# Weight loading and hi/lo splitting reordered into four column parts, with the pipeline's first two groups rescheduled

A Trainium2 kernel in raw Bass, reviewed for correctness before it was run.

## The reference

~~~python
import numpy as np
import jax
import jax.numpy as jnp
def _softmax(x, axis=-1):
    return jax.nn.softmax(x, axis=axis)
def _gelu(x):
    return jax.nn.gelu(x, approximate=True)
def _silu(x):
    return jax.nn.silu(x)
def _sigmoid(x):
    return jax.nn.sigmoid(x)
def _layernorm(x, axis=-1, eps=1e-05):
    m = jnp.mean(x, axis=axis, keepdims=True)
    v = jnp.var(x, axis=axis, keepdims=True)
    return (x - m) / jnp.sqrt(v + eps)
def _scatter_add(tgt, idx, src, axis=0):
    return tgt.at[idx].add(src)
def _segment_sum(src, seg, n):
    return jax.ops.segment_sum(src, seg, n)
kernel_name = 'mk_adj_preln_d1_adj_r2_506873'
def setup_inputs(seed: int=0):
    np.random.seed(seed)
    _w = jnp.asarray
    def _rec_inputs():
        import jax
        import jax.numpy as jnp
        _gk = jax.random.key(seed)
        x = -0.000125 + 0.9999 * jax.random.normal(jax.random.fold_in(_gk, 1), (64, 128, 512), jnp.float32)
        _w = (1.0 + jnp.arange(128, dtype=jnp.float32)) ** (-0.5)
        _w = _w / _w.mean()
        _pij = jnp.clip(0.03125 * _w[:, None] * _w[None, :], 0.0, 1.0)
        _a = jax.random.uniform(jax.random.fold_in(_gk, 2), (128, 128)) < _pij
        adj = _a.astype(jnp.int32)
        return (x, adj)
    x, adj = _rec_inputs()
    def _L0_gnn_setup():
        import jax, jax.numpy as jnp
        import numpy as np
        B, N, E, H = (64, 256, 512, 16)
        DH = E // H
        key = jax.random.key(seed)
        ks = jax.random.split(key, 5)
        x = jax.random.normal(ks[0], (B, N, E), dtype=jnp.float32)
        Wqkv = jax.random.normal(ks[1], (E, 3 * E), dtype=jnp.float32) * 0.02
        bqkv = jnp.zeros((3 * E,), dtype=jnp.float32)
        Wproj = jax.random.normal(ks[2], (E, E), dtype=jnp.float32) * 0.02
        bproj = jnp.zeros((E,), dtype=jnp.float32)
        adj = jax.random.randint(ks[3], (N, N), 0, 2, dtype=jnp.int32)
        return {'x': x, 'Wqkv': Wqkv, 'bqkv': bqkv, 'Wproj': Wproj, 'bproj': bproj, 'adj': adj}
    _L0_gnn_all = _L0_gnn_setup()
    _L0_gnn_in = {k: v for k, v in _L0_gnn_all.items() if k in ('Wqkv', 'bqkv', 'Wproj', 'bproj')}
    del _L0_gnn_all
    return {'x': x, 'adj': adj, 'L0_gnn_Wqkv': _L0_gnn_in['Wqkv'], 'L0_gnn_bqkv': _L0_gnn_in['bqkv'], 'L0_gnn_Wproj': _L0_gnn_in['Wproj'], 'L0_gnn_bproj': _L0_gnn_in['bproj']}
def reference(x, adj, L0_gnn_Wqkv, L0_gnn_bqkv, L0_gnn_Wproj, L0_gnn_bproj):
    import jax
    import jax.numpy as jnp
    def _L0_gnn_ref(x, Wqkv, bqkv, Wproj, bproj, adj):
        import jax, jax.numpy as jnp
        import numpy as np
        B, N, E, H = (64, 256, 512, 16)
        DH = E // H
        b, n, e = x.shape
        h, dh = (H, e // H)
        qkv = (x @ Wqkv + bqkv).reshape(b, n, 3, h, dh)
        qkv = jnp.transpose(qkv, (2, 0, 3, 1, 4))
        q, k, v = (qkv[0], qkv[1], qkv[2])
        mask = adj + jnp.eye(n, dtype=adj.dtype) > 0
        scale = 1.0 / jnp.sqrt(jnp.asarray(dh, dtype=x.dtype))
        scores = jnp.einsum('bhnd,bhmd->bhnm', q, k) * scale
        scores = jnp.where(mask[None, None], scores, jnp.finfo(scores.dtype).min)
        attn = jax.nn.softmax(scores, axis=-1)
        y = jnp.einsum('bhnm,bhmd->bhnd', attn, v)
        y = jnp.transpose(y, (0, 2, 1, 3)).reshape(b, n, e)
        return y @ Wproj + bproj
    h = jnp.maximum(_layernorm(x, axis=-1), 0.0)
    x = x + _L0_gnn_ref(h, L0_gnn_Wqkv, L0_gnn_bqkv, L0_gnn_Wproj, L0_gnn_bproj, adj)
    return x
_drawn_inputs = setup_inputs
def setup_inputs(seed=0):
    import zlib
    import numpy as np
    out = dict(_drawn_inputs(seed))
    spreads = {'L0_gnn_bqkv': (0.0, 0.1), 'L0_gnn_bproj': (0.0, 0.1)}
    factors = {}
    for name, (base, spread) in spreads.items():
        noise = np.random.default_rng([zlib.crc32(name.encode()), seed]).standard_normal(out[name].shape)
        drawn = base * np.exp(spread * noise) if base else spread * noise
        out[name] = jnp.asarray(drawn.astype(out[name].dtype))
    for name, factor in factors.items():
        out[name] = (out[name] * factor).astype(out[name].dtype)
    return out
~~~

## The kernel before

This version passed the check below.

~~~python
from contextlib import ExitStack
import concourse.bass as bass
from concourse import mybir
F32 = mybir.dt.float32
F32R = mybir.dt.float32r
I32 = mybir.dt.int32
ALU = mybir.AluOpType
ACT = mybir.ActivationFunctionType
AX_X = mybir.AxisListType.X
P = 128
HEADS = 16
EPS = 1e-5
MASKED = -(2.0 ** 126)
GROUP = 4
QUADRANT = 32
UNROLL = 2
def wait(engine, semaphore, value):
    if isinstance(value, int) and value <= 0:
        return
    engine.wait_ge(semaphore, value)
def graph_attention_block(nc, x, adj, w_qkv, b_qk_columns, b_v, w_proj, b_proj, out):
    BATCHES, N, E = x.shape
    GROUPS = BATCHES // GROUP
    CHUNKS = E // P
    HPC = HEADS // CHUNKS
    DH = E // HEADS
    SCALE = float(DH) ** -0.5
    assert N == P and DH == QUADRANT and CHUNKS == GROUP and GROUPS % UNROLL == 0
    with ExitStack() as ctx:
        def sb(name, shape, dt=F32):
            return ctx.enter_context(nc.sbuf_tensor(name, shape, dt))
        def bank(name):
            return ctx.enter_context(nc.psum_tensor(name, [P, 512], F32))
        def sem(name):
            return ctx.enter_context(nc.semaphore(name))
        wqkv_hi = sb("wqkv_hi", [P, CHUNKS, 3 * E], F32R)
        wqkv_lo = sb("wqkv_lo", [P, CHUNKS, 3 * E], F32R)
        wproj_hi = sb("wproj_hi", [P, CHUNKS, E], F32R)
        wproj_lo = sb("wproj_lo", [P, CHUNKS, E], F32R)
        bqk = sb("bqk", [P, 2 * CHUNKS])
        bv_rows = sb("bv_rows", [P, E])
        bproj_rows = sb("bproj_rows", [P, E])
        identity = sb("identity", [P, P])
        mask_bias = sb("mask_bias", [P, P])
        minus_half = sb("minus_half", [P, 1])
        x_in = sb("x_in", [P, 2, E])
        stats = sb("stats", [P, 6])
        mean_var = sb("mean_var", [P, 2, 2])
        var_eps = sb("var_eps", [P, 2, 1])
        rstd = sb("rstd", [P, 2, 1])
        normed = sb("normed", [P, E])
        ht_hi = sb("ht_hi", [P, 2, CHUNKS, GROUP * N], F32R)
        ht_lo = sb("ht_lo", [P, 2, CHUNKS, GROUP * N], F32R)
        qt_hi = sb("qt_hi", [P, 2, CHUNKS, GROUP * N], F32R)
        qt_lo = sb("qt_lo", [P, 2, CHUNKS, GROUP * N], F32R)
        kt = sb("kt", [P, 2, CHUNKS, GROUP * N])
        v = sb("v", [P, 2 * GROUP, E])
        kdiag_hi = sb("kdiag_hi", [P, CHUNKS, HPC * N], F32R)
        kdiag_lo = sb("kdiag_lo", [P, CHUNKS, HPC * N], F32R)
        probs = sb("probs", [P, CHUNKS, HPC * N])
        row_max = sb("row_max", [P, HEADS])
        neg_max = sb("neg_max", [P, HEADS])
        row_sum = sb("row_sum", [P, HEADS])
        inv_sum = sb("inv_sum", [P, HEADS])
        pt = sb("pt", [P, 2, HPC * N])
        yt_hi = sb("yt_hi", [P, CHUNKS, N], F32R)
        yt_lo = sb("yt_lo", [P, CHUNKS, N], F32R)
        residual = sb("residual", [P, 2, E])
        ps_scores = [bank("ps_scores0"), bank("ps_scores1")]
        ps_pt = [bank("ps_pt0"), bank("ps_pt1")]
        ps_qk = bank("ps_qk")
        ps_vo = bank("ps_vo")
        ps_ht = bank("ps_ht")
        ps_yt = bank("ps_yt")
        x_loaded = [sem("x_loaded0"), sem("x_loaded1")]
        res_loaded = [sem("res_loaded0"), sem("res_loaded1")]
        stored = [sem("stored0"), sem("stored1")]
        consts_loaded = sem("consts_loaded")
        wqkv_loaded = sem("wqkv_loaded")
        wproj_loaded = sem("wproj_loaded")
        zeroed = sem("zeroed")
        identity_ready = sem("identity_ready")
        mask_step = sem("mask_step")
        w_hi_ready = sem("w_hi_ready")
        wqkv_ready = sem("wqkv_ready")
        wproj_ready = sem("wproj_ready")
        stats_ready = sem("stats_ready")
        moments_ready = sem("moments_ready")
        eps_added = sem("eps_added")
        rstd_ready = sem("rstd_ready")
        normed_ready = sem("normed_ready")
        ht_in_psum = sem("ht_in_psum")
        ht_hi_ready = sem("ht_hi_ready")
        ht_ready = sem("ht_ready")
        k_in_psum = sem("k_in_psum")
        kt_ready = sem("kt_ready")
        q_in_psum = sem("q_in_psum")
        q_hi_ready = sem("q_hi_ready")
        q_ready = sem("q_ready")
        v_in_psum = sem("v_in_psum")
        v_ready = sem("v_ready")
        kdiag_hi_ready = sem("kdiag_hi_ready")
        kdiag_ready = sem("kdiag_ready")
        scores_in_psum = sem("scores_in_psum")
        scores_masked = sem("scores_masked")
        max_ready = sem("max_ready")
        neg_max_ready = sem("neg_max_ready")
        exp_ready = sem("exp_ready")
        inv_sum_ready = sem("inv_sum_ready")
        probs_ready = sem("probs_ready")
        pt_in_psum = sem("pt_in_psum")
        pt_ready = sem("pt_ready")
        pv_done = sem("pv_done")
        yt_hi_ready = sem("yt_hi_ready")
        yt_ready = sem("yt_ready")
        proj_in_psum = sem("proj_in_psum")
        res_biased = sem("res_biased")
        out_ready = sem("out_ready")
        def wqkv_stage(k):
            flat = kt if k < 2 else v
            flat = flat[:, :, :, :].rearrange("p a c n -> p (a c n)") if k < 2 else flat[:, :, :].rearrange("p b e -> p (b e)")
            return flat[:, (k % 2) * 3 * E:(k % 2 + 1) * 3 * E]
        wproj_stage = probs
        adj_int = pt[:, 0, 0:P].bitcast(I32)
        def by_head(tile):
            return tile.rearrange("p (h n) -> p h n", h=HPC)
        def pipeline(engine, step):
            first, last = 3, GROUPS - 1
            turns = (last - first + 1) // UNROLL
            for i in range(first):
                for t in range(GROUP):
                    step(i, t, i % 2, i < GROUPS, 1 <= i, 2 <= i, i == 2 and t == 0)
            with engine.Fori(first, first + turns * UNROLL, UNROLL) as base:
                for u in range(UNROLL):
                    for t in range(GROUP):
                        step(base + u, t, (first + u) % 2, True, True, True, False)
            for i in range(first + turns * UNROLL, GROUPS + 2):
                for t in range(GROUP):
                    step(i, t, i % 2, i < GROUPS, i <= GROUPS, True, False)
        def has_next(i, t):
            return not isinstance(i, int) or 0 <= 4 * (i - 2) + t + 1 < BATCHES
        block = ctx.enter_context(nc.Block())
        @block.sync
        def _(sp):
            def load_x(f, slot, uses):
                wait(sp, normed_ready, f - 1)
                sp.dma_start(x_in[:, slot, :], x[bass.ds(f, 1)].rearrange("b n e -> (b n) e")).then_inc(x_loaded[slot], 16)
            def store(b, slot):
                sp.wait_ge(out_ready, b + 1)
                sp.dma_start(out[bass.ds(b, 1)].rearrange("b n e -> (b n) e"), residual[:, slot, :]).then_inc(stored[slot], 16)
            load_x(0, 0, 0)
            load_x(1, 1, 0)
            sp.dma_start(adj_int, adj).then_inc(consts_loaded, 16)
            sp.dma_start(bqk[:, :], b_qk_columns).then_inc(consts_loaded, 16)
            sp.dma_start(bv_rows[:, :], b_v.to_broadcast([P, E])).then_inc(consts_loaded, 16)
            sp.dma_start(bproj_rows[:, :], b_proj.to_broadcast([P, E])).then_inc(consts_loaded, 16)
            for k in range(CHUNKS):
                sp.dma_start(wqkv_stage(k), w_qkv[k * P:(k + 1) * P, :]).then_inc(wqkv_loaded, 16)
            sp.dma_start(wproj_stage[:, :, :], w_proj.rearrange("(k p) n -> p k n", p=P)).then_inc(wproj_loaded, 16)
            def step(i, t, par, front, middle, attention, opening):
                slot = t % 2
                if front and not (isinstance(i, int) and i == 0 and t < 2):
                    load_x(4 * i + t, slot, 0)
                if attention:
                    a = 4 * (i - 2) + t
                    earlier = isinstance(i, int) and i == 2 and t < 2
                    if not earlier:
                        store(a - 2, slot)
                        sp.wait_ge(stored[slot], 16 * (2 * (i - 2) + t // 2))
                    sp.dma_start(residual[:, slot, :], x[bass.ds(a, 1)].rearrange("b n e -> (b n) e")).then_inc(res_loaded[slot], 16)
            pipeline(sp, step)
            for b in (BATCHES - 2, BATCHES - 1):
                store(b, b % 2)
            for slot in range(2):
                sp.wait_ge(stored[slot], 16 * (BATCHES // 2))
        @block.gpsimd
        def _(pool):
            nc.gpsimd.memset(identity[:, :], 0.0).then_inc(zeroed, 1)
            nc.gpsimd.memset(minus_half[:, :], -0.5).then_inc(zeroed, 1)
            pool.wait_ge(zeroed, 2)
            nc.gpsimd.affine_select(out=identity[:, :], in_=identity[:, :], compare_op=ALU.not_equal, fill=1.0, base=0,
                                    pattern=[[-1, P]], channel_multiplier=1).then_inc(identity_ready, 1)
            nc.gpsimd.memset(kdiag_hi[:, :, :].bitcast(F32), 0.0).then_inc(zeroed, 1)
            nc.gpsimd.memset(kdiag_lo[:, :, :].bitcast(F32), 0.0).then_inc(zeroed, 1)
            def inverse_std(f, slot):
                pool.wait_ge(eps_added, f + 1)
                nc.gpsimd.tensor_tensor(rstd[:, slot, :], var_eps[:, slot, :], minus_half[:, :], ALU.pow).then_inc(rstd_ready, 1)
            def normalise_probs(a, c):
                pool.wait_ge(inv_sum_ready, 4 * a + c + 1)
                heads = slice(HPC * c, HPC * (c + 1))
                nc.gpsimd.tensor_tensor(by_head(probs[:, c, :]), by_head(probs[:, c, :]),
                                        inv_sum[:, heads].unsqueeze(2).to_broadcast([P, HPC, N]),
                                        ALU.mult).then_inc(probs_ready, 1)
            def step(i, t, par, front, middle, attention, opening):
                a = 4 * (i - 2) + t
                if attention:
                    slot = t % 2
                    pool.wait_ge(res_loaded[slot], 16 * (2 * (i - 2) + t // 2 + 1))
                    pool.wait_ge(consts_loaded, 64)
                    nc.gpsimd.tensor_tensor(residual[:, slot, :], residual[:, slot, :], bproj_rows[:, :],
                                            ALU.add).then_inc(res_biased, 1)
                    normalise_probs(a, 0)
                if front:
                    inverse_std(4 * i + t, t % 2)
                if attention:
                    normalise_probs(a, 1)
                    normalise_probs(a, 2)
                    normalise_probs(a, 3)
            pipeline(pool, step)
        @block.scalar
        def _(act):
            act.wait_ge(wqkv_loaded, 16 * CHUNKS)
            for k in range(CHUNKS):
                nc.scalar.activation(wqkv_hi[:, k, :], wqkv_stage(k), ACT.Copy).then_inc(w_hi_ready, 1)
            act.wait_ge(wproj_loaded, 16)
            nc.scalar.activation(wproj_hi[:, :, :], wproj_stage[:, :, :], ACT.Copy).then_inc(w_hi_ready, 1)
            act.wait_ge(consts_loaded, 64)
            def exp_chunk(a, c):
                act.wait_ge(neg_max_ready, 4 * a + c + 1)
                for h in range(HPC * c, HPC * (c + 1)):
                    tile = probs[:, c, N * (h % HPC):N * (h % HPC + 1)]
                    last = nc.scalar.activation(tile, tile, ACT.Exp, bias=neg_max[:, h:h + 1], accum_out=row_sum[:, h:h + 1])
                last.then_inc(exp_ready, 1)
            def pt_chunk(a, c):
                act.wait_ge(pt_in_psum, 4 * a + c + 1)
                wait(act, pv_done, 4 * a + c - 1)
                nc.scalar.activation(pt[:, c % 2, :], ps_pt[c % 2][:, :], ACT.Copy).then_inc(pt_ready, 1)
            def step(i, t, par, front, middle, attention, opening):
                f, m, a = 4 * i + t, 4 * (i - 1) + t, 4 * (i - 2) + t
                if attention:
                    exp_chunk(a, 0)
                if middle:
                    act.wait_ge(k_in_psum, m + 1)
                    wait(act, kdiag_ready, 16 * (i - 2))
                    nc.scalar.activation(kt[:, 1 - par, t, :], ps_qk[:, :], ACT.Identity,
                                         bias=bqk[:, CHUNKS + t:CHUNKS + t + 1]).then_inc(kt_ready, 1)
                if attention:
                    exp_chunk(a, 1)
                    exp_chunk(a, 2)
                    exp_chunk(a, 3)
                    pt_chunk(a, 0)
                if middle:
                    act.wait_ge(q_in_psum, m + 1)
                    wait(act, scores_in_psum, 16 * (i - 2))
                    nc.scalar.activation(qt_hi[:, 1 - par, t, :], ps_qk[:, :], ACT.Identity,
                                         bias=bqk[:, t:t + 1]).then_inc(q_hi_ready, 1)
                if attention:
                    pt_chunk(a, 1)
                    pt_chunk(a, 2)
                    pt_chunk(a, 3)
                if front:
                    act.wait_ge(ht_in_psum, f + 1)
                    wait(act, v_in_psum, 4 * (i - 1))
                    nc.scalar.activation(ht_hi[:, par, :, N * t:N * (t + 1)], ps_ht[:, :].rearrange("p (k n) -> p k n", k=CHUNKS),
                                         ACT.Relu).then_inc(ht_hi_ready, 1)
                if attention:
                    act.wait_ge(pv_done, 4 * (a + 1))
                    wait(act, proj_in_psum, a)
                    nc.scalar.activation(yt_hi[:, :, :], ps_yt[:, :].rearrange("p (c n) -> p c n", c=CHUNKS),
                                         ACT.Copy).then_inc(yt_hi_ready, 1)
            pipeline(act, step)
        @block.vector
        def _(dve):
            def row_stats(slot, loads):
                dve.wait_ge(x_loaded[slot], 16 * loads)
                nc.vector.bn_stats(stats[:, :], x_in[:, slot, :]).then_inc(stats_ready, 1)
            def moments(f, slot):
                nc.vector.bn_aggr(mean_var[:, slot, :], stats[:, :]).then_inc(moments_ready, 1)
                dve.wait_ge(moments_ready, f + 1)
                nc.vector.tensor_scalar(var_eps[:, slot, :], mean_var[:, slot, 1:2], EPS, None, ALU.add).then_inc(eps_added, 1)
            def normalise(f, slot):
                dve.wait_ge(rstd_ready, f + 1)
                wait(dve, ht_in_psum, f)
                nc.vector.tensor_scalar(normed[:, :], x_in[:, slot, :], mean_var[:, slot, 0:1], rstd[:, slot, :],
                                        ALU.subtract, ALU.mult).then_inc(normed_ready, 1)
            def split_qkv():
                for k in range(CHUNKS):
                    dve.wait_ge(w_hi_ready, k + 1)
                    last = nc.vector.tensor_tensor(wqkv_lo[:, k, :], wqkv_stage(k), wqkv_hi[:, k, :].bitcast(F32), ALU.subtract)
                last.then_inc(wqkv_ready, 1)
            def split_proj():
                dve.wait_ge(w_hi_ready, CHUNKS + 1)
                nc.vector.tensor_tensor(wproj_lo[:, :, :], wproj_stage[:, :, :], wproj_hi[:, :, :].bitcast(F32),
                                        ALU.subtract).then_inc(wproj_ready, 1)
            def make_mask():
                dve.wait_ge(consts_loaded, 64)
                dve.wait_ge(identity_ready, 1)
                nc.vector.tensor_tensor(mask_bias[:, :], adj_int, identity[:, :], ALU.add).then_inc(mask_step, 1)
                dve.wait_ge(mask_step, 1)
                nc.vector.tensor_scalar(mask_bias[:, :], mask_bias[:, :], 0.0, None, ALU.is_gt).then_inc(mask_step, 1)
                dve.wait_ge(mask_step, 2)
                nc.vector.tensor_scalar(mask_bias[:, :], mask_bias[:, :], 1.0, -MASKED, ALU.subtract, ALU.mult).then_inc(mask_step, 1)
                dve.wait_ge(mask_step, 3)
            def masked_max(a, c):
                dve.wait_ge(scores_in_psum, 4 * a + c + 1)
                wait(dve, pt_in_psum, 4 * a + c - 3)
                nc.vector.scalar_tensor_tensor(out=by_head(probs[:, c, :]), in0=by_head(ps_scores[c % 2][:, :]), scalar=SCALE,
                                               in1=mask_bias[:, :].unsqueeze(1).to_broadcast([P, HPC, N]),
                                               op0=ALU.mult, op1=ALU.add).then_inc(scores_masked, 1)
                heads = slice(HPC * c, HPC * (c + 1))
                dve.wait_ge(scores_masked, 4 * a + c + 1)
                nc.vector.tensor_reduce(row_max[:, heads], by_head(probs[:, c, :]), AX_X, ALU.max).then_inc(max_ready, 1)
                dve.wait_ge(max_ready, 4 * a + c + 1)
                nc.vector.tensor_scalar(neg_max[:, heads], row_max[:, heads], -1.0, None, ALU.mult).then_inc(neg_max_ready, 1)
            def invert_sum(a, c):
                heads = slice(HPC * c, HPC * (c + 1))
                dve.wait_ge(exp_ready, 4 * a + c + 1)
                nc.vector.reciprocal(inv_sum[:, heads], row_sum[:, heads]).then_inc(inv_sum_ready, 1)
            def step(i, t, par, front, middle, attention, opening):
                f, m, a = 4 * i + t, 4 * (i - 1) + t, 4 * (i - 2) + t
                if attention:
                    masked_max(a, 0)
                if front:
                    row_stats(t % 2, 2 * i + t // 2 + 1)
                if attention:
                    masked_max(a, 1)
                if front:
                    dve.wait_ge(stats_ready, f + 1)
                if attention:
                    invert_sum(a, 0)
                if front:
                    moments(f, t % 2)
                if attention:
                    masked_max(a, 2)
                    invert_sum(a, 1)
                    masked_max(a, 3)
                    invert_sum(a, 2)
                if has_next(i, t):
                    nxt, npar, nt = (a + 1, par if t < 3 else 1 - par, (t + 1) % GROUP)
                    dve.wait_ge(kt_ready, group_steps(i, t))
                    if attention:
                        dve.wait_ge(scores_in_psum, 4 * (a + 1))
                    dve.wait_ge(zeroed, 4)
                    for j in range(HPC):
                        rows = slice(QUADRANT * j, QUADRANT * (j + 1))
                        nc.vector.tensor_copy(kdiag_hi[rows, :, N * j:N * (j + 1)],
                                              kt[rows, npar, :, N * nt:N * (nt + 1)]).then_inc(kdiag_hi_ready, 1)
                if attention and not opening:
                    add_residual(a - 1, (t - 1) % 2)
                if has_next(i, t):
                    for j in range(HPC):
                        rows = slice(QUADRANT * j, QUADRANT * (j + 1))
                        dve.wait_ge(kdiag_hi_ready, 4 * nxt + j + 1)
                        nc.vector.tensor_tensor(kdiag_lo[rows, :, N * j:N * (j + 1)], kt[rows, npar, :, N * nt:N * (nt + 1)],
                                                kdiag_hi[rows, :, N * j:N * (j + 1)].bitcast(F32),
                                                ALU.subtract).then_inc(kdiag_ready, 1)
                if attention:
                    invert_sum(a, 3)
                if front:
                    normalise(f, t % 2)
                if middle:
                    dve.wait_ge(q_hi_ready, m + 1)
                    nc.vector.scalar_tensor_tensor(out=qt_lo[:, 1 - par, t, :], in0=ps_qk[:, :], scalar=bqk[:, t:t + 1],
                                                   in1=qt_hi[:, 1 - par, t, :].bitcast(F32),
                                                   op0=ALU.add, op1=ALU.subtract).then_inc(q_ready, 1)
                    dve.wait_ge(v_in_psum, m + 1)
                    wait(dve, pv_done, 16 * (i - 2))
                    nc.vector.tensor_tensor(v[:, GROUP * (1 - par) + t, :], ps_vo[:, :], bv_rows[:, :], ALU.add).then_inc(v_ready, 1)
                if front:
                    dve.wait_ge(ht_hi_ready, f + 1)
                    nc.vector.scalar_tensor_tensor(out=ht_lo[:, par, :, N * t:N * (t + 1)],
                                                   in0=ps_ht[:, :].rearrange("p (k n) -> p k n", k=CHUNKS), scalar=0.0,
                                                   in1=ht_hi[:, par, :, N * t:N * (t + 1)].bitcast(F32),
                                                   op0=ALU.max, op1=ALU.subtract).then_inc(ht_ready, 1)
                if attention:
                    dve.wait_ge(yt_hi_ready, a + 1)
                    nc.vector.tensor_tensor(yt_lo[:, :, :], ps_yt[:, :].rearrange("p (c n) -> p c n", c=CHUNKS),
                                            yt_hi[:, :, :].bitcast(F32), ALU.subtract).then_inc(yt_ready, 1)
                if isinstance(i, int) and i == 0 and t == 0:
                    make_mask()
                    split_qkv()
                    split_proj()
            def group_steps(i, t):
                return 4 * (i - 1) if t < GROUP - 1 else 4 * i
            def add_residual(b, slot):
                dve.wait_ge(proj_in_psum, b + 1)
                dve.wait_ge(res_biased, b + 1)
                nc.vector.tensor_tensor(residual[:, slot, :], ps_vo[:, :], residual[:, slot, :], ALU.add).then_inc(out_ready, 1)
            pipeline(dve, step)
            add_residual(BATCHES - 1, (BATCHES - 1) % 2)
        @block.tensor
        def _(pe):
            pe.wait_ge(identity_ready, 1)
            def three_passes(out_tile, stationary, moving, ks, first, last):
                (s_hi, s_lo), (m_hi, m_lo) = stationary, moving
                for k in ks:
                    for n, (s, m) in enumerate(((s_hi, m_hi), (s_hi, m_lo), (s_lo, m_hi))):
                        done = nc.tensor.matmul(out_tile, s(k), m(k), start=(first and k == ks[0] and n == 0),
                                                stop=(last and k == ks[-1] and n == 2))
                return done
            def projection(out_tile, stationary, moving, half):
                ks = list(range(CHUNKS // 2)) if half == 0 else list(range(CHUNKS // 2, CHUNKS))
                return three_passes(out_tile, stationary, moving, ks, half == 0, half == 1)
            def parts(hi, lo, at):
                return (lambda k: at(hi, k)), (lambda k: at(lo, k))
            def qk_half(i, t, par, offset, half):
                return projection(ps_qk[:, :],
                                  parts(wqkv_hi, wqkv_lo, lambda w, k: w[:, k, offset + P * t:offset + P * (t + 1)]),
                                  parts(ht_hi, ht_lo, lambda h, k: h[:, 1 - par, k, :]), half)
            def k_half(i, t, par, half):
                m = 4 * (i - 1) + t
                if half == 0:
                    if t == 0:
                        pe.wait_ge(wqkv_ready, 1)
                        pe.wait_ge(ht_ready, 4 * i)
                    wait(pe, q_ready, m)
                done = qk_half(i, t, par, E, half)
                if half == 1:
                    done.then_inc(k_in_psum, 1)
            def q_half(i, t, par, half):
                m = 4 * (i - 1) + t
                if half == 0:
                    pe.wait_ge(kt_ready, m + 1)
                done = qk_half(i, t, par, 0, half)
                if half == 1:
                    done.then_inc(q_in_psum, 1)
            def v_half(i, t, par, half, after_projection):
                if half == 0 and after_projection:
                    pe.wait_ge(out_ready, 4 * (i - 2) + t)
                elif half == 0:
                    wait(pe, v_ready, 4 * (i - 1) + t)
                done = projection(ps_vo[:, :],
                                  parts(ht_hi, ht_lo, lambda h, k: h[:, 1 - par, k, N * t:N * (t + 1)]),
                                  parts(wqkv_hi, wqkv_lo, lambda w, k: w[:, k, 2 * E:3 * E]), half)
                if half == 1:
                    done.then_inc(v_in_psum, 1)
            def proj_half(b, vs, half):
                if half == 0:
                    pe.wait_ge(wproj_ready, 1)
                    pe.wait_ge(yt_ready, b + 1)
                    pe.wait_ge(v_ready, vs)
                done = projection(ps_vo[:, :], parts(yt_hi, yt_lo, lambda y, k: y[:, k, :]),
                                  parts(wproj_hi, wproj_lo, lambda w, k: w[:, k, :]), half)
                if half == 1:
                    done.then_inc(proj_in_psum, 1)
            def scores(i, t, par, c):
                a = 4 * (i - 2) + t
                if c == 0:
                    pe.wait_ge(kdiag_ready, 4 * (a + 1))
                    if t == 0:
                        pe.wait_ge(q_ready, 4 * (i - 1))
                wait(pe, scores_masked, 4 * a + c - 1)
                three_passes(ps_scores[c % 2][:, :],
                             parts(qt_hi, qt_lo, lambda q, _: q[:, par, c, N * t:N * (t + 1)]),
                             parts(kdiag_hi, kdiag_lo, lambda k, _: k[:, c, :]), [0], True, True).then_inc(scores_in_psum, 1)
            def transpose_probs(a, c):
                pe.wait_ge(probs_ready, 4 * a + c + 1)
                wait(pe, pt_ready, 4 * a + c - 1)
                for j in range(HPC):
                    last = nc.tensor.transpose(ps_pt[c % 2][:, N * j:N * (j + 1)], probs[:, c, N * j:N * (j + 1)], identity[:, :])
                last.then_inc(pt_in_psum, 1)
            def pv(i, t, par, c):
                a = 4 * (i - 2) + t
                if c == 0:
                    pe.wait_ge(v_ready, a + 1)
                    wait(pe, yt_ready, a)
                pe.wait_ge(pt_ready, 4 * a + c + 1)
                for j in range(HPC):
                    h = HPC * c + j
                    last = nc.tensor.matmul(ps_yt[QUADRANT * j:QUADRANT * (j + 1), N * c:N * (c + 1)],
                                            v[:, GROUP * par + t, DH * h:DH * (h + 1)],
                                            pt[:, c % 2, N * j:N * (j + 1)], start=True, stop=True)
                last.then_inc(pv_done, 1)
            def transpose_rows(f):
                pe.wait_ge(normed_ready, f + 1)
                wait(pe, ht_ready, f)
                for k in range(CHUNKS):
                    last = nc.tensor.transpose(ps_ht[:, N * k:N * (k + 1)], normed[:, P * k:P * (k + 1)], identity[:, :])
                last.then_inc(ht_in_psum, 1)
            def step(i, t, par, front, middle, attention, opening):
                f, a = 4 * i + t, 4 * (i - 2) + t
                v_steps = 4 * (i - 1) + t
                if not middle or (isinstance(i, int) and i > GROUPS):
                    v_steps = BATCHES
                if attention:
                    scores(i, t, par, 0)
                if middle:
                    k_half(i, t, par, 0)
                if attention:
                    scores(i, t, par, 1)
                if middle:
                    k_half(i, t, par, 1)
                if attention:
                    scores(i, t, par, 2)
                    if not opening:
                        proj_half(a - 1, v_steps, 0)
                    scores(i, t, par, 3)
                    if not opening:
                        proj_half(a - 1, v_steps, 1)
                if middle:
                    q_half(i, t, par, 0)
                if attention:
                    transpose_probs(a, 0)
                if middle:
                    q_half(i, t, par, 1)
                if attention:
                    transpose_probs(a, 1)
                if middle:
                    v_half(i, t, par, 0, attention and not opening)
                if attention:
                    transpose_probs(a, 2)
                    pv(i, t, par, 0)
                if middle:
                    v_half(i, t, par, 1, attention and not opening)
                if attention:
                    transpose_probs(a, 3)
                    pv(i, t, par, 1)
                if front:
                    transpose_rows(f)
                if attention:
                    pv(i, t, par, 2)
                    pv(i, t, par, 3)
            pipeline(pe, step)
            proj_half(BATCHES - 1, BATCHES, 0)
            proj_half(BATCHES - 1, BATCHES, 1)
def kernel(x, adj, L0_gnn_Wqkv, L0_gnn_bqkv, L0_gnn_Wproj, L0_gnn_bproj):
    import numpy as np
    import concourse.bacc as bacc
    from concourse.bass_utils import run_bass_kernel_spmd
    e = L0_gnn_Wproj.shape[0]
    bqkv = np.asarray(L0_gnn_bqkv)
    arrays = {
        "x": np.ascontiguousarray(x),
        "adj": np.ascontiguousarray(adj),
        "w_qkv": np.ascontiguousarray(L0_gnn_Wqkv),
        "b_qk_columns": np.ascontiguousarray(bqkv[:2 * e].reshape(2 * e // P, P).T),
        "b_v": np.ascontiguousarray(bqkv[2 * e:].reshape(1, e)),
        "w_proj": np.ascontiguousarray(L0_gnn_Wproj),
        "b_proj": np.ascontiguousarray(np.asarray(L0_gnn_bproj).reshape(1, e)),
    }
    nc = bacc.Bacc("TRN2", target_bir_lowering=False, num_devices=1)
    args = [nc.dram_tensor(f"in_{name}", a.shape, mybir.dt.from_np(a.dtype), kind="ExternalInput").ap()
            for name, a in arrays.items()]
    out = nc.dram_tensor("out_0", arrays["x"].shape, F32, kind="ExternalOutput").ap()
    graph_attention_block(nc, *args, out)
    r = run_bass_kernel_spmd(nc, [{f"in_{name}": a for name, a in arrays.items()}], core_ids=[0])
    return r.results[0]["out_0"]
~~~

## The change

The change shortens the start of the kernel. The K, Q, V and projection weights are loaded as four separate DMAs with their own semaphores, staged in halves of `v`, in `kt[:, 1]` and in `probs`, and split into high and low parts just before each is needed. Mask building moves out of the first step, and in the group with no attention work the V projection runs before Q, so the engines overlap from the first batch. In the steady state only `invert_sum(a, 3)` moves, ahead of the `kdiag_lo` subtractions.

~~~diff
--- before.py
+++ after.py
@@ -75,16 +75,14 @@
         x_loaded = [sem("x_loaded0"), sem("x_loaded1")]
         res_loaded = [sem("res_loaded0"), sem("res_loaded1")]
         stored = [sem("stored0"), sem("stored1")]
         consts_loaded = sem("consts_loaded")
-        wqkv_loaded = sem("wqkv_loaded")
-        wproj_loaded = sem("wproj_loaded")
+        w_loaded = [sem("w_k_loaded"), sem("w_q_loaded"), sem("w_v_loaded"), sem("w_proj_loaded")]
         zeroed = sem("zeroed")
         identity_ready = sem("identity_ready")
         mask_step = sem("mask_step")
         w_hi_ready = sem("w_hi_ready")
-        wqkv_ready = sem("wqkv_ready")
-        wproj_ready = sem("wproj_ready")
+        w_ready = sem("w_ready")
         stats_ready = sem("stats_ready")
         moments_ready = sem("moments_ready")
         eps_added = sem("eps_added")
         rstd_ready = sem("rstd_ready")
@@ -115,13 +113,17 @@
         yt_ready = sem("yt_ready")
         proj_in_psum = sem("proj_in_psum")
         res_biased = sem("res_biased")
         out_ready = sem("out_ready")
-        def wqkv_stage(k):
-            flat = kt if k < 2 else v
-            flat = flat[:, :, :, :].rearrange("p a c n -> p (a c n)") if k < 2 else flat[:, :, :].rearrange("p b e -> p (b e)")
-            return flat[:, (k % 2) * 3 * E:(k % 2 + 1) * 3 * E]
-        wproj_stage = probs
+        def part(w, n):
+            return w[:, :, n * E:(n + 1) * E]
+        weights = [
+            (v[:, 0:GROUP, :], part(wqkv_hi, 1), part(wqkv_lo, 1)),
+            (v[:, GROUP:2 * GROUP, :], part(wqkv_hi, 0), part(wqkv_lo, 0)),
+            (kt[:, 1, :, :], part(wqkv_hi, 2), part(wqkv_lo, 2)),
+            (probs[:, :, :], wproj_hi[:, :, :], wproj_lo[:, :, :]),
+        ]
+        W_K, W_Q, W_V, W_PROJ = range(4)
         adj_int = pt[:, 0, 0:P].bitcast(I32)
         def by_head(tile):
             return tile.rearrange("p (h n) -> p h n", h=HPC)
         def pipeline(engine, step):
@@ -141,27 +143,31 @@
             return not isinstance(i, int) or 0 <= 4 * (i - 2) + t + 1 < BATCHES
         block = ctx.enter_context(nc.Block())
         @block.sync
         def _(sp):
-            def load_x(f, slot, uses):
+            def load_x(f, slot):
                 wait(sp, normed_ready, f - 1)
                 sp.dma_start(x_in[:, slot, :], x[bass.ds(f, 1)].rearrange("b n e -> (b n) e")).then_inc(x_loaded[slot], 16)
             def store(b, slot):
                 sp.wait_ge(out_ready, b + 1)
                 sp.dma_start(out[bass.ds(b, 1)].rearrange("b n e -> (b n) e"), residual[:, slot, :]).then_inc(stored[slot], 16)
-            load_x(0, 0, 0)
-            load_x(1, 1, 0)
+            def load_weights(n):
+                source = w_proj if n == W_PROJ else w_qkv[:, (E, 0, 2 * E)[n]:(2 * E, E, 3 * E)[n]]
+                sp.dma_start(weights[n][0], source.rearrange("(k p) n -> p k n", p=P)).then_inc(w_loaded[n], 16)
+            load_x(0, 0)
+            load_x(1, 1)
+            load_weights(W_K)
+            load_weights(W_Q)
             sp.dma_start(adj_int, adj).then_inc(consts_loaded, 16)
             sp.dma_start(bqk[:, :], b_qk_columns).then_inc(consts_loaded, 16)
             sp.dma_start(bv_rows[:, :], b_v.to_broadcast([P, E])).then_inc(consts_loaded, 16)
             sp.dma_start(bproj_rows[:, :], b_proj.to_broadcast([P, E])).then_inc(consts_loaded, 16)
-            for k in range(CHUNKS):
-                sp.dma_start(wqkv_stage(k), w_qkv[k * P:(k + 1) * P, :]).then_inc(wqkv_loaded, 16)
-            sp.dma_start(wproj_stage[:, :, :], w_proj.rearrange("(k p) n -> p k n", p=P)).then_inc(wproj_loaded, 16)
+            load_weights(W_V)
+            load_weights(W_PROJ)
             def step(i, t, par, front, middle, attention, opening):
                 slot = t % 2
                 if front and not (isinstance(i, int) and i == 0 and t < 2):
-                    load_x(4 * i + t, slot, 0)
+                    load_x(4 * i + t, slot)
                 if attention:
                     a = 4 * (i - 2) + t
                     earlier = isinstance(i, int) and i == 2 and t < 2
                     if not earlier:
@@ -208,14 +214,12 @@
                     normalise_probs(a, 3)
             pipeline(pool, step)
         @block.scalar
         def _(act):
-            act.wait_ge(wqkv_loaded, 16 * CHUNKS)
-            for k in range(CHUNKS):
-                nc.scalar.activation(wqkv_hi[:, k, :], wqkv_stage(k), ACT.Copy).then_inc(w_hi_ready, 1)
-            act.wait_ge(wproj_loaded, 16)
-            nc.scalar.activation(wproj_hi[:, :, :], wproj_stage[:, :, :], ACT.Copy).then_inc(w_hi_ready, 1)
-            act.wait_ge(consts_loaded, 64)
+            def split_high(n):
+                act.wait_ge(w_loaded[n], 16)
+                stage, high, _ = weights[n]
+                nc.scalar.activation(high, stage, ACT.Copy).then_inc(w_hi_ready, 1)
             def exp_chunk(a, c):
                 act.wait_ge(neg_max_ready, 4 * a + c + 1)
                 for h in range(HPC * c, HPC * (c + 1)):
                     tile = probs[:, c, N * (h % HPC):N * (h % HPC + 1)]
@@ -229,8 +233,10 @@
                 f, m, a = 4 * i + t, 4 * (i - 1) + t, 4 * (i - 2) + t
                 if attention:
                     exp_chunk(a, 0)
                 if middle:
+                    if isinstance(i, int) and i == 1 and t == 0:
+                        act.wait_ge(consts_loaded, 64)
                     act.wait_ge(k_in_psum, m + 1)
                     wait(act, kdiag_ready, 16 * (i - 2))
                     nc.scalar.activation(kt[:, 1 - par, t, :], ps_qk[:, :], ACT.Identity,
                                          bias=bqk[:, CHUNKS + t:CHUNKS + t + 1]).then_inc(kt_ready, 1)
@@ -257,8 +263,10 @@
                     act.wait_ge(pv_done, 4 * (a + 1))
                     wait(act, proj_in_psum, a)
                     nc.scalar.activation(yt_hi[:, :, :], ps_yt[:, :].rearrange("p (c n) -> p c n", c=CHUNKS),
                                          ACT.Copy).then_inc(yt_hi_ready, 1)
+                if isinstance(i, int) and (i, t) in ((0, 0), (0, 1), (0, 3), (1, 0)):
+                    split_high({(0, 0): W_K, (0, 1): W_Q, (0, 3): W_V, (1, 0): W_PROJ}[i, t])
             pipeline(act, step)
         @block.vector
         def _(dve):
             def row_stats(slot, loads):
@@ -272,17 +280,22 @@
                 dve.wait_ge(rstd_ready, f + 1)
                 wait(dve, ht_in_psum, f)
                 nc.vector.tensor_scalar(normed[:, :], x_in[:, slot, :], mean_var[:, slot, 0:1], rstd[:, slot, :],
                                         ALU.subtract, ALU.mult).then_inc(normed_ready, 1)
-            def split_qkv():
-                for k in range(CHUNKS):
-                    dve.wait_ge(w_hi_ready, k + 1)
-                    last = nc.vector.tensor_tensor(wqkv_lo[:, k, :], wqkv_stage(k), wqkv_hi[:, k, :].bitcast(F32), ALU.subtract)
-                last.then_inc(wqkv_ready, 1)
-            def split_proj():
-                dve.wait_ge(w_hi_ready, CHUNKS + 1)
-                nc.vector.tensor_tensor(wproj_lo[:, :, :], wproj_stage[:, :, :], wproj_hi[:, :, :].bitcast(F32),
-                                        ALU.subtract).then_inc(wproj_ready, 1)
+            def split_low(n):
+                dve.wait_ge(w_hi_ready, n + 1)
+                stage, high, low = weights[n]
+                nc.vector.tensor_tensor(low, stage, high.bitcast(F32), ALU.subtract).then_inc(w_ready, 1)
+            def keep_v(m, i, t, par):
+                dve.wait_ge(v_in_psum, m + 1)
+                wait(dve, pv_done, 16 * (i - 2))
+                nc.vector.tensor_tensor(v[:, GROUP * (1 - par) + t, :], ps_vo[:, :], bv_rows[:, :], ALU.add).then_inc(v_ready, 1)
+            def low_ht(f, t, par):
+                dve.wait_ge(ht_hi_ready, f + 1)
+                nc.vector.scalar_tensor_tensor(out=ht_lo[:, par, :, N * t:N * (t + 1)],
+                                               in0=ps_ht[:, :].rearrange("p (k n) -> p k n", k=CHUNKS), scalar=0.0,
+                                               in1=ht_hi[:, par, :, N * t:N * (t + 1)].bitcast(F32),
+                                               op0=ALU.max, op1=ALU.subtract).then_inc(ht_ready, 1)
             def make_mask():
                 dve.wait_ge(consts_loaded, 64)
                 dve.wait_ge(identity_ready, 1)
                 nc.vector.tensor_tensor(mask_bias[:, :], adj_int, identity[:, :], ALU.add).then_inc(mask_step, 1)
@@ -307,8 +320,13 @@
                 dve.wait_ge(exp_ready, 4 * a + c + 1)
                 nc.vector.reciprocal(inv_sum[:, heads], row_sum[:, heads]).then_inc(inv_sum_ready, 1)
             def step(i, t, par, front, middle, attention, opening):
                 f, m, a = 4 * i + t, 4 * (i - 1) + t, 4 * (i - 2) + t
+                if isinstance(i, int) and (i, t) == (1, 0):
+                    split_low(W_V)
+                if isinstance(i, int) and (i, t) == (1, 1):
+                    split_low(W_PROJ)
+                    make_mask()
                 if attention:
                     masked_max(a, 0)
                 if front:
                     row_stats(t % 2, 2 * i + t // 2 + 1)
@@ -319,8 +337,12 @@
                 if attention:
                     invert_sum(a, 0)
                 if front:
                     moments(f, t % 2)
+                    if not middle and t > 0:
+                        low_ht(f - 1, t - 1, par)
+                        if t == 2:
+                            split_low(W_K)
                 if attention:
                     masked_max(a, 2)
                     invert_sum(a, 1)
                     masked_max(a, 3)
@@ -336,41 +358,37 @@
                         nc.vector.tensor_copy(kdiag_hi[rows, :, N * j:N * (j + 1)],
                                               kt[rows, npar, :, N * nt:N * (nt + 1)]).then_inc(kdiag_hi_ready, 1)
                 if attention and not opening:
                     add_residual(a - 1, (t - 1) % 2)
+                if attention:
+                    invert_sum(a, 3)
                 if has_next(i, t):
                     for j in range(HPC):
                         rows = slice(QUADRANT * j, QUADRANT * (j + 1))
                         dve.wait_ge(kdiag_hi_ready, 4 * nxt + j + 1)
                         nc.vector.tensor_tensor(kdiag_lo[rows, :, N * j:N * (j + 1)], kt[rows, npar, :, N * nt:N * (nt + 1)],
                                                 kdiag_hi[rows, :, N * j:N * (j + 1)].bitcast(F32),
                                                 ALU.subtract).then_inc(kdiag_ready, 1)
-                if attention:
-                    invert_sum(a, 3)
                 if front:
                     normalise(f, t % 2)
+                if middle and not attention:
+                    keep_v(m, i, t, par)
                 if middle:
                     dve.wait_ge(q_hi_ready, m + 1)
                     nc.vector.scalar_tensor_tensor(out=qt_lo[:, 1 - par, t, :], in0=ps_qk[:, :], scalar=bqk[:, t:t + 1],
                                                    in1=qt_hi[:, 1 - par, t, :].bitcast(F32),
                                                    op0=ALU.add, op1=ALU.subtract).then_inc(q_ready, 1)
-                    dve.wait_ge(v_in_psum, m + 1)
-                    wait(dve, pv_done, 16 * (i - 2))
-                    nc.vector.tensor_tensor(v[:, GROUP * (1 - par) + t, :], ps_vo[:, :], bv_rows[:, :], ALU.add).then_inc(v_ready, 1)
-                if front:
-                    dve.wait_ge(ht_hi_ready, f + 1)
-                    nc.vector.scalar_tensor_tensor(out=ht_lo[:, par, :, N * t:N * (t + 1)],
-                                                   in0=ps_ht[:, :].rearrange("p (k n) -> p k n", k=CHUNKS), scalar=0.0,
-                                                   in1=ht_hi[:, par, :, N * t:N * (t + 1)].bitcast(F32),
-                                                   op0=ALU.max, op1=ALU.subtract).then_inc(ht_ready, 1)
+                if middle and attention:
+                    keep_v(m, i, t, par)
+                if front and middle:
+                    low_ht(f, t, par)
+                if front and not middle and t == GROUP - 1:
+                    low_ht(f, t, par)
+                    split_low(W_Q)
                 if attention:
                     dve.wait_ge(yt_hi_ready, a + 1)
                     nc.vector.tensor_tensor(yt_lo[:, :, :], ps_yt[:, :].rearrange("p (c n) -> p c n", c=CHUNKS),
                                             yt_hi[:, :, :].bitcast(F32), ALU.subtract).then_inc(yt_ready, 1)
-                if isinstance(i, int) and i == 0 and t == 0:
-                    make_mask()
-                    split_qkv()
-                    split_proj()
             def group_steps(i, t):
                 return 4 * (i - 1) if t < GROUP - 1 else 4 * i
             def add_residual(b, slot):
                 dve.wait_ge(proj_in_psum, b + 1)
@@ -400,22 +418,26 @@
             def k_half(i, t, par, half):
                 m = 4 * (i - 1) + t
                 if half == 0:
                     if t == 0:
-                        pe.wait_ge(wqkv_ready, 1)
+                        pe.wait_ge(w_ready, W_K + 1)
                         pe.wait_ge(ht_ready, 4 * i)
                     wait(pe, q_ready, m)
                 done = qk_half(i, t, par, E, half)
                 if half == 1:
                     done.then_inc(k_in_psum, 1)
             def q_half(i, t, par, half):
                 m = 4 * (i - 1) + t
                 if half == 0:
+                    if t == 0:
+                        pe.wait_ge(w_ready, W_Q + 1)
                     pe.wait_ge(kt_ready, m + 1)
                 done = qk_half(i, t, par, 0, half)
                 if half == 1:
                     done.then_inc(q_in_psum, 1)
             def v_half(i, t, par, half, after_projection):
+                if half == 0 and t == 0:
+                    pe.wait_ge(w_ready, W_V + 1)
                 if half == 0 and after_projection:
                     pe.wait_ge(out_ready, 4 * (i - 2) + t)
                 elif half == 0:
                     wait(pe, v_ready, 4 * (i - 1) + t)
@@ -425,9 +447,9 @@
                 if half == 1:
                     done.then_inc(v_in_psum, 1)
             def proj_half(b, vs, half):
                 if half == 0:
-                    pe.wait_ge(wproj_ready, 1)
+                    pe.wait_ge(w_ready, W_PROJ + 1)
                     pe.wait_ge(yt_ready, b + 1)
                     pe.wait_ge(v_ready, vs)
                 done = projection(ps_vo[:, :], parts(yt_hi, yt_lo, lambda y, k: y[:, k, :]),
                                   parts(wproj_hi, wproj_lo, lambda w, k: w[:, k, :]), half)
@@ -486,23 +508,26 @@
                         proj_half(a - 1, v_steps, 0)
                     scores(i, t, par, 3)
                     if not opening:
                         proj_half(a - 1, v_steps, 1)
+                if middle and not attention:
+                    v_half(i, t, par, 0, False)
+                    v_half(i, t, par, 1, False)
                 if middle:
                     q_half(i, t, par, 0)
                 if attention:
                     transpose_probs(a, 0)
                 if middle:
                     q_half(i, t, par, 1)
                 if attention:
                     transpose_probs(a, 1)
-                if middle:
-                    v_half(i, t, par, 0, attention and not opening)
+                if middle and attention:
+                    v_half(i, t, par, 0, not opening)
                 if attention:
                     transpose_probs(a, 2)
                     pv(i, t, par, 0)
-                if middle:
-                    v_half(i, t, par, 1, attention and not opening)
+                if middle and attention:
+                    v_half(i, t, par, 1, not opening)
                 if attention:
                     transpose_probs(a, 3)
                     pv(i, t, par, 1)
                 if front:
~~~

## The check

The check is the build for the chip, then a run in the instruction-level simulator with its race detector on. The run must end, and the outputs must be finite and agree with the reference within bounds. The ways it can end:

A. it passes
B. a data race: two accesses to the same memory (SBUF, PSUM or DRAM) that nothing orders, a PSUM bank conflict among them
C. a semaphore race: a wait that different increments can meet, or an increment or clear that is not ordered with a wait and can change what the wait sees
D. deadlock or hang: instructions wait on each other for ever, whether the build finds the cycle, the simulator stops, or the run times out
E. NaN or inf turns up in an output or on the way
F. wrong values: finite, but they differ from the reference by more than the check allows
G. a read of memory that was never written or still holds another tile's data, or an access out of bounds
H. the build refuses the kernel: no space, an operand or instruction that the hardware rules do not allow, or a check of the builder such as low-precision accumulation
I. the chip stops the program with an error

## The review, before the run

The steady loop is almost unchanged, so the risk lies in steps i = 0, 1 and 2, where waits and staging buffers moved.

**Staging buffers.**
- W_K sits in `v[:, 0:4]`. `keep_v` first overwrites it at i=1, after `v_in_psum`. PE raises that only after `pe.wait_ge(w_ready, W_V + 1)`, by which point `split_low(W_K)` has completed. Safe.
- W_Q sits in `v[:, 4:8]`, first overwritten at i=2. Safe.
- W_V sits in `kt[:, 1]`. ACT overwrites it at (2,0) after `k_in_psum` ≥ 5. That needs `q_ready` ≥ 4, which DVE raises well after `split_low(W_V)`. Safe.
- W_PROJ sits in `probs`. The first `masked_max` follows `scores_in_psum` ≥ 1, which needs `kdiag_ready` ≥ 4 from DVE step (1,3), after `split_low(W_PROJ)`. Safe.
- `adj_int` in `pt` is read at (1,1). ACT overwrites it at (2,0), through a chain that includes DVE's `inv_sum_ready`. Safe.

**Counts.** `w_hi_ready` rises at ACT (0,0), (0,1), (0,3) and (1,0), in the order K, Q, V, proj. `w_ready` rises at DVE (0,2), (0,3), (1,0) and (1,1), in the same order. The `n + 1` waits match.

**Deadlock.** In group 0, `low_ht(f - 1)` precedes `normalise(f)`, and PE's `ht_ready` ≥ f is met. At (1,0) DVE runs `split_low(W_V)` before PE needs 3. At (1,1) `split_low(W_PROJ)` needs ACT's last action of (1,0), which depends only on `transpose_rows(4)` and on DMAs that SP issues without a wait. The earlier `invert_sum(a, 3)` needs only `masked_max(a, 3)`, already issued. No cycle.

**`ht` reuse.** At i=1, V now precedes Q, so ACT's `wait(act, v_in_psum, 4 * (i - 1))` no longer covers Q's reads. ACT has already waited for `q_in_psum` ≥ 4 at (1,3), and DVE's `ht_lo` write follows ACT. Safe.

**PSUM.** `ps_qk` is still guarded by `kt_ready` and `q_ready`, `ps_vo` by `v_ready` or `out_ready`, and `ps_ht` by `ht_ready`. The `start` flags are unchanged.

**Shapes and numerics.** Each stage, high and low view is [128, 4, 512]. The column starts `(E, 0, 2 * E)` agree with `part(…, 1/0/2)`. The arithmetic is unchanged.

**Constants: the least trusted place.** Four DMAs raise `consts_loaded` to 64. Previously `make_mask` ran on DVE at (0,0), and its `dve.wait_ge(consts_loaded, 64)` covered every later DVE use. It now runs at the top of (1,1).

DVE step (1,0) already calls `keep_v(0, …)`, which reads `bv_rows`: `nc.vector.tensor_tensor(v[...], ps_vo[:, :], bv_rows[:, :], ALU.add)`. What DVE has waited on by then:
- `w_hi_ready` ≥ 3 and `ht_hi_ready` ≥ 4, both from ACT steps in group 0, before ACT waits for the constants.
- `rstd_ready` ≥ 5. Pool waits for the constants only under `attention`.
- `v_in_psum` ≥ 1. PE reaches it through `ht_ready` ≥ 4 and `w_ready` ≥ 3. PE's `kt_ready` wait would inherit ACT's new constants wait, but it is in `q_half`, which now comes after `v_half`.

`keep_v` also now precedes the `qt_lo` operation, whose `q_hi_ready` wait would have carried that knowledge. So no semaphore path joins the `bv_rows` DMA to this read.

The only link is that `load_weights(W_V)` is issued later on the same SP queue and its completion is waited for. The Trainium skill's page "DMA: Bandwidth & Descriptors" says completion is not FIFO per issuing engine, so issue order proves nothing. The values would probably be right in simulated time, but a happens-before detector should report DMA write against DVE read. ACT's read of `bqk`, DVE's read of `bqk` and Pool's read of `bproj_rows` are covered.

The remaining chance of a pass rests on the detector treating one DMA queue as ordered.

A 21%, B 71%, C 2%, D 2%, E 0.5%, F 1%, G 1.5%, H 0.5%, I 0.5%

Forecast: B

## The result

The version passed the check.

## Why

The pass settles that the run ended, that the values agreed and that the race detector reported nothing. It does not say which ordering the detector credited for the one read that has no semaphore of its own.

**`bv_rows` at step (1,0).** `keep_v` reads `bv_rows` before DVE's own `dve.wait_ge(consts_loaded, 64)`, which now sits in `make_mask` at (1,1). DVE does, however, wait on later DMAs of the same SP queue.
- SP issues `load_x(0)`, `load_x(1)`, W_K, W_Q, the four constants, W_V, W_PROJ, and only then `load_x(2)` onward.
- `row_stats(t % 2, 2 * i + t // 2 + 1)` waits for `x_loaded[0]` ≥ 32 at (0,2) and ≥ 48 at (1,0), so for loads 2 and 4.
- ACT's `act.wait_ge(w_loaded[n], 16)` for W_V reaches DVE through `w_hi_ready` ≥ 3.

The Trainium skill's page "DMA: Bandwidth & Descriptors" gives a reason why this can be enough. The semaphore increment is a strongly ordered write that lands after every earlier write of that SDMA engine. Each of these plain DMAs on the SP queue uses the largest k ≤ 16 that divides the slowest non-size-1 dimension on both sides. For `bv_rows`, the x loads and W_V that dimension is 128, so k is 16 and the later full count covers all the engines that wrote `bv_rows`. Whether the detector reasons this way, or simply orders one queue, is not shown.

**Other constants.** ACT waits at (1,0) before reading `bqk`. DVE's read of `bqk` follows `q_hi_ready`. Pool waits before reading `bproj_rows`.

**Weight splits.** `w_hi_ready` and `w_ready` both rise in the order K, Q, V, projection, so each `n + 1` wait has one meaning. V now comes before Q in group 1, and `pe.wait_ge(w_ready, W_V + 1)` in `v_half` protects it; without that line PE could read the V weights while ACT or DVE writes them (not run).

**Place of the splits.** `split_high(W_PROJ)` ends ACT's step (1,0), and DVE waits for it at the top of (1,1). One step later it would deadlock (not run): ACT at (1,1) would first wait for `ht_in_psum` ≥ 6. That needs DVE's `normalise(5)`, which comes after DVE's wait for `w_hi_ready` ≥ 4.

**Staging reuse.** `keep_v` at i=1 overwrites W_K after PE has waited for `w_ready` ≥ 3. W_V in `kt[:, 1]` is overwritten at (2,0), after `q_ready` ≥ 4. W_PROJ in `probs` is overwritten by the first `masked_max`, after DVE's wait for `scores_in_psum` ≥ 1, which PE raises behind `kdiag_ready` ≥ 4 from DVE step (1,3), after `split_low(W_PROJ)`.

**`ht` reuse.** With V before Q, `v_in_psum` ≥ 4 no longer covers Q's reads at i=1. ACT's wait for `q_in_psum` ≥ 4 at (1,3) does, and DVE's `ht_lo` write follows through `ht_hi_ready`.

## On a chip

The `bv_rows` read at (1,0) rests on later DMAs of the SP queue having completed. The Trainium skill's page "DMA: Bandwidth & Descriptors" supports that while all of them run on 16 engines, but it also says that one queue does not order DMAs and advises waiting on the first DMA's own semaphore. No chip run is shown.

## The review in hindsight

The forecast was B and the run passed. The observation was sound: no wait on `consts_loaded` reaches DVE before `keep_v` at (1,0). The step that the page does not bear out for these DMAs is "completion is not FIFO per issuing engine, so issue order proves nothing".

That took the page's conclusion without its condition. The page's example is a later k = 1 DMA after an earlier k = 16 DMA, and the same passage says that a semaphore write lands after every earlier write from its engine. Working out k from the shapes gives 16 for `bv_rows`, W_V and the x loads, so by the page's account the later completions cover the earlier write.

The review also said the only link was W_V. `row_stats` makes DVE wait directly on `x_loaded`, for loads issued after the constants.

Finally, "a happens-before detector should report" assumed, without evidence, how the detector treats DMAs of one queue. The closing sentence named that very condition for a pass but left it at 21%. The checks of counts, staging buffers and deadlock held.

## What to carry to other kernels

When a wait is moved later, list every read it used to cover and look for what still orders each one, later DMAs of the same queue included. For two DMAs on one sync or scalar (HWDGE) queue with no wait between them, the later one's full count can stand for all of the earlier one only if it runs on every engine the earlier one used, so work out k from the slowest non-size-1 dimension of both sides. Where the order rests on that alone, a wait on the first DMA's own semaphore is the ordering the skill page recommends.
